# A change to a kernel

A Trainium2 kernel in raw Bass. Each change is traced through the code before it is run; then its result is given, and at the end why.

## The inputs

The reference program's inputs, by name, type and shape:

~~~text
L0_attn_x: float32 [4, 2048, 256]
L0_attn_w_q: float32 [256, 256]
L0_attn_w_k: float32 [256, 256]
L0_attn_w_v: float32 [256, 256]
L0_attn_w_o: float32 [256, 256]
L0_attn_b_o: float32 [256]
L0_ffn_gate_w: float32 [8, 256]
L0_ffn_gate_b: float32 [8]
L0_ffn_w1: float32 [8, 512, 256]
L0_ffn_b1: float32 [8, 512]
L0_ffn_w3: float32 [8, 512, 256]
L0_ffn_b3: float32 [8, 512]
L0_ffn_w2: float32 [8, 256, 256]
L0_ffn_b2: float32 [8, 256]
L0_ffn_sw1: float32 [512, 256]
L0_ffn_sb1: float32 [512]
L0_ffn_sw3: float32 [512, 256]
L0_ffn_sb3: float32 [512]
L0_ffn_sw2: float32 [256, 256]
L0_ffn_sb2: float32 [256]
~~~

## The kernel

This version passes the check below. Parts that the changes do not touch are left out, as marked.

~~~python
from contextlib import ExitStack
import numpy as np
import concourse.bass as bass
from concourse import mybir
P = 128
B, SEQ, D = 4, 2048, 256
T = B * SEQ
H, HD = 16, 16
PREFIX = (224 // 16) ** 2
E, F = 8, 256
KT = D // P
CH = 512
TPC = CH // P
# ... lines 14 to 20 stand in the diff
K_SLOTS = (0, 1, 2, 0, 1, 0)
SROWS = len(Q_SLOTS) * HD
GUARD = 3
KROWS = SROWS + GUARD
MASKED = -1.0e38
VA_W = 32
GREATEST = 3.0e38
ROUTED = 2 * T // CH + E
ROWS = (NCH + ROUTED) * CH
NEC = NCH + ROUTED
# ... lines 31 to 38 left out
I32 = mybir.dt.int32
U32 = mybir.dt.uint32
# ... lines 41 to 47 stand in the diff
        self.sems = []
        ctx.callback(self.end)
# ... lines 50 to 53 left out
    def sb(self, name, shape, dt=F32):
        return self.ctx.enter_context(self.nc.sbuf_tensor(f"{self.name}_{name}", shape, dt))
    def sb2(self, name, shape, dt=F32):
        return [self.sb(f"{name}{s}", shape, dt) for s in range(2)]
    def ps(self, name, shape):
        return self.ctx.enter_context(self.nc.psum_tensor(f"{self.name}_{name}", shape, F32))
    def sem(self, name):
        self.sems.append(self.nc.alloc_semaphore(f"{self.name}_{name}"))
        return self.sems[-1]
    def sem2(self, name):
        return [self.sem(f"{name}{s}") for s in range(2)]
def in_steps(eng, count, step):
# ... lines 66 to 72 left out
    half = count // 2
# ... lines 74 to 82 left out
def in_rounds(eng, count, round_):
    round_(0)
    with eng.Fori(1, count) as it:
        round_(it)
def chunk_of(n, s):
    return bass.ds(n * 2 + s, 1)
def bcast(ap, at, shape):
    return ap.unsqueeze(at).broadcast_to(shape)
def build(nc, x, w_q, w_k, w_v, w_o, b_o, gate_w, gate_b, w1, b1, w3, b3, w2, b2,
          sw1, sb1, sw3, sb3, sw2, sb2, out):
# ... lines 93 to 100 stand in the diff
    rows_out = dram("rows_out", (ROWS, D))
    w_scr = dram("w_scr", (E + 1, P, WROW))
    x_ch = x.rearrange("b (c j p) d -> (b c) p j d", j=TPC, p=P)
    out_ch = out.rearrange("b (c j p) d -> (b c) p j d", j=TPC, p=P)
    ctx_ch = ctx_scr.rearrange("(c j p) d -> c p j d", j=TPC, p=P)
    rin_ch = rows_in.rearrange("(c j p) d -> c p j d", j=TPC, p=P)
    rout_ch = rows_out.rearrange("(c j p) d -> c p j d", j=TPC, p=P)
    with ExitStack() as whole:
        keep = Phase(nc, whole, "keep")
        ident = keep.sb("ident", [P, P])
# ... lines 111 to 130 left out
def prepare_weights(nc, ident, power, minus_one, heads_of, wqkv, wo, gw, w_q, w_k, w_v, w_o, gate_w,
                    w1, b1, w3, b3, w2, b2, sw1, sb1, sw3, sb3, sw2, sb2, w_scr, guard):
    with ExitStack() as ctx:
        ph = Phase(nc, ctx, "prep")
        raw = ph.sb("raw", [P, 4, KT, D])
        graw = ph.sb("graw", [E, D])
        zeros = ph.sb("zeros", [P, SEQ // 2])
# ... lines 138 to 142 left out
        iz = ph.sem("identity_zeroed")
        loaded = ph.sem("weights_loaded")
        turned = ph.sem("weights_transposed")
        hi_done = ph.sem("hi_done")
        lo_done = ph.sem("lo_done")
        zeroed = ph.sem("scratch_zeroed")
        e_loaded = ph.sem2("expert_loaded")
        e_turned = ph.sem("expert_bank_transposed")
        e_copied_a = ph.sem("expert_bank_copied_by_scalar")
        e_copied_v = ph.sem("expert_bank_copied_by_vector")
        e_stored = ph.sem2("expert_stored")
        dst = [(wqkv, 0), (wqkv, 1), (wqkv, 2), (wo, 0)]
        def half(pair, which, m):
            buf, at = pair
            return buf[which][:, :, at * D:(at + 1) * D]
        def sources(e):
            if e is None:
                return sw1, sb1, sw3, sb3, sw2, sb2
            pick = lambda w: w[bass.ds(e, 1)].rearrange(
                "a r c -> (a r) c" if len(w.shape) == 3 else "a r -> (a r)")
            return tuple(pick(w) for w in (w1, b1, w3, b3, w2, b2))
        with nc.Block() as block:
            @block.gpsimd
            def _(pool):
                nc.gpsimd.memset(ident[:], 0.0).then_inc(iz, 1)
                nc.gpsimd.memset(power[:], -0.5).then_inc(made, 1)
                nc.gpsimd.memset(minus_one[:], -1.0).then_inc(made, 1)
                nc.gpsimd.memset(zeros[:], 0.0).then_inc(made, 1)
# ... lines 171 to 174 left out
                for m in range(4):
                    at = m * (P // HD)
                    own = heads_of[:, m, at:at + P // HD]
                    nc.gpsimd.memset(own, 1.0).then_inc(iz, 1)
                    pool.wait_ge(iz, 3 + 3 * m)
                    nc.gpsimd.affine_select(out=own, in_=own, compare_op=ALU.is_ge, fill=0.0, base=0,
                                            pattern=[[-HD, P // HD]], channel_multiplier=1).then_inc(iz, 1)
                    pool.wait_ge(iz, 4 + 3 * m)
                    nc.gpsimd.affine_select(out=own, in_=own, compare_op=ALU.is_ge, fill=0.0, base=HD - 1,
# ... lines 184 to 192 stand in the diff
                for m, w in enumerate((w_q, w_k, w_v, w_o)):
                    sp.dma_start(raw[:, m], w.rearrange("(o p) i -> p o i", p=P)).then_inc(loaded, 16)
                sp.dma_start(graw[:], gate_w).then_inc(loaded, 16)
                def load(e, n, s):
                    a1, c1, a3, c3, a2, c2 = sources(e)
                    sp.wait_ge(e_stored[s], n * 16)
                    for i, w in enumerate((a1, a3)):
                        for par in range(2):
                            sp.dma_start(ein[s][:, i * FB + 2 * par:i * FB + 2 * par + 2, :],
                                         w.rearrange("(o p two) d -> two p o d", p=P, two=2)[par])\
                                .then_inc(e_loaded[s], 16)
                    sp.dma_start(ein[s][:, 2 * FB:, :], a2.rearrange("(o p) f -> p o f", p=P))\
                        .then_inc(e_loaded[s], 16)
                    for i, c in enumerate((c1, c3)):
                        for par in range(2):
                            with nc.allow_non_contiguous_dma(reason="a few biases, one to a partition"):
                                sp.dma_start(eout[s][:, WM + i * FB + 2 * par:WM + i * FB + 2 * par + 2],
                                             c.rearrange("(o p two) -> two p o", p=P, two=2)[par])\
                                    .then_inc(e_loaded[s], 16)
                    sp.dma_start(eout[s][:, WM + 2 * FB:], bcast(c2, 0, [P, D])).then_inc(e_loaded[s], 16)
# ... lines 213 to 217 left out
            def _(pe):
                pe.wait_ge(made, 4)
                for m in range(4):
                    pe.wait_ge(loaded, 16 * 5)
                    if m >= 3:
                        pe.wait_ge(lo_done, m - 2)
                    for k in range(KT):
                        for o in range(KT):
                            last = nc.tensor.transpose(pt[m % 3][:, k * D + o * P:k * D + (o + 1) * P],
                                                       raw[:, m, o, k * P:(k + 1) * P], ident[:])
                    last.then_inc(turned, 1)
                pe.wait_ge(lo_done, 2)
                for k in range(KT):
                    last = nc.tensor.transpose(pt[1][:, k * E:(k + 1) * E], graw[:, k * P:(k + 1) * P],
                                               ident[0:E, 0:E])
                last.then_inc(turned, 1)
                def turn(n, s, banks):
                    pe.wait_ge(e_loaded[s], (n + 1) * 160)
                    for i in range(5):
# ... lines 237 to 240 left out
                        if i < 4:
                            w, k = i // 2, i % 2
                            for o in range(FB):
                                last = nc.tensor.transpose(pe5[i][:, o * P:(o + 1) * P],
                                                           ein[s][:, w * FB + o, k * P:(k + 1) * P], ident[:])
                        else:
                            for k in range(KT):
                                for o in range(KT):
                                    last = nc.tensor.transpose(
# ... lines 250 to 311 left out
def transposes(nc, psum, src, ident):
    for k in range(KT):
        for j in range(TPC):
            last = nc.tensor.transpose(psum[:, k, j * P:(j + 1) * P], src[:, j, k * P:(k + 1) * P], ident[:])
    return last
PARTS3 = ((0, 0), (0, 1), (1, 0))
def product(nc, psum, left, right, lsl, rsl):
    steps = [(k, a, b) for k in range(KT) for a, b in PARTS3]
    for i, (k, a, b) in enumerate(steps):
        last = nc.tensor.matmul(psum, left[a][:, k, lsl], right[b][:, k, rsl],
                                start=(i == 0), stop=(i == len(steps) - 1))
    return last
def project(nc, ident, power, minus_one, heads_of, norms, wqkv, x_ch, qk_parts, va_scr):
    with ExitStack() as ctx:
        ph = Phase(nc, ctx, "proj")
# ... lines 327 to 333 left out
        shift = ph.sb2("shift", [P, TPC])
        xt = [[ph.sb(f"xt{s}_{h}", [P, KT, CH], F32R) for h in ("hi", "lo")] for s in range(2)]
# ... lines 336 to 342 stand in the diff
        x_loaded, x_normed = ph.sem2("x_loaded"), ph.sem2("x_normed")
        stats_done, mv_done = ph.sem2("stats_done"), ph.sem2("mv_done")
        stats_seen, mv_seen = ph.sem("stats_seen"), ph.sem("mv_seen")
# ... lines 346 to 348 left out
        q_done, v_done = ph.sem2("qk_product_done"), ph.sem2("v_product_done")
        q1, qr1, q2, q3 = (ph.sem2(f"q_{n}") for n in ("part1", "rest1", "part2", "part3"))
# ... lines 351 to 358 stand in the diff
            @block.sync
            def _(sp):
                def load(n, s):
                    sp.wait_ge(x_normed[s], n * TPC)
                    sp.dma_start(xin[s][:], x_ch[chunk_of(n, s)].rearrange("a p j d -> p (a j) d"))\
                        .then_inc(x_loaded[s], 16)
                def step(at):
                    n, s = at(0)
                    if not at(-1):
                        load(0, 0)
                        load(0, 1)
                        load(1, 0)
                    if at(3):
                        load(*at(3))
                    sp.wait_ge(q3[s], n * 2 + 2)
                    for side in range(2):
                        for part in range(3):
# ... lines 376 to 395 stand in the diff
                in_pairs(pool, NCH, step)
            @block.tensor
            def _(pe):
                def turn(n, s):
# ... lines 400 to 406 left out
                    transposes(nc, psT, xn[s], ident).then_inc(turned[s], 1)
                def step(n, s, nxt, prv):
# ... lines 409 to 411 left out
                    for side in range(2):
                        if s == 1:
                            pe.wait_ge(squared[0], n * 2 + side + 1)
                        else:
                            pe.wait_ge(squared[1], n * 2)
                        for m in range(2):
                            at = (2 * side + m) * P
                            last = product(nc, psP[side][:, m * CH:(m + 1) * CH], wqkv, xt[s],
                                           slice(at, at + P), slice(0, CH))
                        last.then_inc(q_done[s], 1)
# ... lines 422 to 430 stand in the diff
                    last.then_inc(v_done[s], 1)
                    if nxt is not None:
# ... lines 433 to 436 left out
                    for m in range(4):
                        last = nc.tensor.matmul(psT[0:2 * H, 0, :], heads_of[:, m], square[:, m],
                                                start=(m == 0), stop=(m == 3))
                    last.then_inc(summed[s], 1)
                in_pairs(pe, NCH, step)
            @block.scalar
            def _(act):
# ... lines 444 to 446 left out
                def normalize(n, s):
                    act.wait_ge(shift_done[s], n + 1)
                    act.wait_ge(turned[s], n)
                    for j in range(TPC):
                        nc.scalar.activation(xn[s][:, j], xin[s][:, j], ACT.Identity, bias=shift[s][:, j:j + 1],
                                             scale=rstd[s][:, j:j + 1]).then_inc(x_normed[s], 1)
                def step(n, s, nxt, prv):
# ... lines 454 to 460 left out
                    for side in range(2):
                        act.wait_ge(q_done[s], n * 2 + side + 1)
# ... lines 463 to 468 left out
                    for side in range(2):
                        act.wait_ge(qr1[s], n * 2 + side + 1)
# ... lines 471 to 476 left out
            def _(dve):
# ... lines 478 to 490 left out
                def step(n, s, nxt, prv):
# ... lines 492 to 499 left out
                    for side in range(2):
                        dve.wait_ge(q1[s], n * 2 + side + 1)
                        V.tensor_tensor(rest[side][:], psP[side][:].rearrange("p (m t) -> p m t", m=2),
                                        qk[s][:, 0, 2 * side:2 * side + 2], ALU.subtract).then_inc(qr1[s], 1)
# ... lines 504 to 506 left out
                        measure(n + 1, s)
                    for side in range(2):
# ... lines 509 to 519 stand in the diff
SAFE = 40.0
def find_maxima(nc, ident, norms, qk_parts, guard):
    with ExitStack() as ctx:
        ph = Phase(nc, ctx, "max")
        greatest = ph.sb("greatest", [2 * H, 1])
        row = ph.sb("row", [1, 2 * H])
        bounds = ph.sb("bounds", [1, H])
# ... lines 527 to 529 left out
        qs = ph.sb("qs", [SROWS, SEQ], BF16)
        ks = ph.sb("ks", [SROWS, SEQ], BF16)
        identb = ph.sb("identb", [P, P], BF16)
        tri = ph.sb("tri", [P, P], BF16)
        pre = ph.sb("pre", [P, P], BF16)
        top = ph.sb("top", [P, SEQ // P])
        minus = ph.sb("minus", [P, SEQ // P])
        rest = ph.sb("rest", [SEQ // P, 2, P])
        part = ph.sb("part", [SEQ // P, GUARD, P], BF16)
        pss = ph.ps("scores", [P, SEQ])
        pst = ph.ps("turned", [P, P])
        zeroed, made = ph.sem("masks_zeroed"), ph.sem("masks_made")
# ... lines 542 to 557 stand in the diff
            @block.vector
            def _(dve):
# ... lines 560 to 562 left out
                V.tensor_copy(row[:], pst[0:1, 0:2 * H]).then_inc(step, 1)
                dve.wait_ge(step, 2)
                V.tensor_tensor(bounds[:], row[:, 0:H], row[:, H:], ALU.mult).then_inc(step, 1)
# ... lines 566 to 568 left out
                V.tensor_scalar(flagf[:], bound[:], SAFE * SAFE * HD, None, ALU.is_gt).then_inc(step, 1)
# ... lines 570 to 572 left out
            def _(pe):
                pe.wait_ge(step, 1)
                nc.tensor.transpose(pst[0:1, 0:2 * H], greatest[:], ident[0:2 * H, 0:2 * H]).then_inc(row_turned, 1)
            @block.gpsimd
            def _(pool):
                nc.gpsimd.memset(identb[:], 0.0).then_inc(zeroed, 1)
                nc.gpsimd.memset(tri[:], 0.0).then_inc(zeroed, 1)
                nc.gpsimd.memset(pre[:], 0.0).then_inc(zeroed, 1)
                pool.wait_ge(zeroed, 3)
                nc.gpsimd.affine_select(out=identb[:], in_=identb[:], compare_op=ALU.not_equal, fill=1.0,
                                        base=0, pattern=[[-1, P]], channel_multiplier=1).then_inc(made, 1)
                left = PREFIX - P
                nc.gpsimd.affine_select(out=tri[:], in_=tri[:], compare_op=ALU.is_ge, fill=MASKED,
                                        base=0, pattern=[[-1, P]], channel_multiplier=1).then_inc(made, 1)
                nc.gpsimd.affine_select(out=pre[:, left:], in_=pre[:, left:], compare_op=ALU.is_ge, fill=MASKED,
                                        base=-left, pattern=[[-1, P - left]], channel_multiplier=1)\
                    .then_inc(made, 1)
        with nc.Block() as block:
# ... lines 591 to 609 stand in the diff
                        masked = (t + 1) * P > PREFIX
                        pe.wait_ge(tops, n * QT + t + 1)
                        for c in range(0, keys, CH):
                            end = min(c + CH, keys)
                            diagonal = masked and end == keys
                            last = nc.tensor.matmul(pss[:, c:end], qs[:, t * P:(t + 1) * P], ks[:, c:end],
                                                    start=True, stop=not diagonal)
                            if diagonal:
                                mask = pre if t * P < PREFIX else tri
                                last = nc.tensor.matmul(pss[:, keys - P:keys], identb[:], mask[:],
                                                        start=False, stop=True)
                        last.then_inc(scored, 1)
                    pe.wait_ge(negated, n + 1)
                    nc.tensor.transpose(pst[0:QT, :], minus[:], ident[:]).then_inc(minus_turned, 1)
                all_heads(pe, head)
            @block.vector
# ... lines 626 to 632 stand in the diff
                        V.tensor_reduce(top[:, t:t + 1], pss[:, 0:keys], AX_X, ALU.max).then_inc(tops, 1)
                    dve.wait_ge(tops, n * QT + QT + 1)
                    V.tensor_scalar(minus[:], top[:], -1.0, None, ALU.mult).then_inc(negated, 1)
                    dve.wait_ge(minus_turned, n + 1)
                    dve.wait_ge(stored, n * 16 * GUARD + 1)
                    V.tensor_copy(part[:, 0], pst[0:QT, :]).then_inc(cut, 1)
                    dve.wait_ge(cut, n * 5 + 1)
                    V.tensor_tensor(rest[:, 0], pst[0:QT, :], part[:, 0], ALU.subtract).then_inc(cut, 1)
                    dve.wait_ge(cut, n * 5 + 2)
                    V.tensor_copy(part[:, 1], rest[:, 0]).then_inc(cut, 1)
                    dve.wait_ge(cut, n * 5 + 3)
                    V.tensor_tensor(rest[:, 1], rest[:, 0], part[:, 1], ALU.subtract).then_inc(cut, 1)
                    dve.wait_ge(cut, n * 5 + 4)
                    V.tensor_copy(part[:, 2], rest[:, 1]).then_inc(cut, 1)
# ... lines 647 to 656 stand in the diff
    for c in range(BCH):
        diagonal = TPC * c
        for kt in range(diagonal):
            yield c, ((kt, 0, 0),), 0
        yield c, ((diagonal, 0, 0),), 0
        if c == 0:
            assert P < PREFIX < 2 * P
            yield c, ((1, 0, 0),), 0
            yield c, ((2, 2 * P, 2 * P), (3, 3 * P, P)), P
        else:
            yield c, ((diagonal + 1, P, P), (diagonal + 3, 3 * P, 0)), 0
# ... lines 668 to 674 stand in the diff
COPY = VALUES
TURN = VALUES + 1
FINISH = VALUES + 1
# ... lines 678 to 725 stand in the diff
            def here(g, it, lag):
                u = g - lag
                if u < 0:
                    return None if isinstance(it, int) and it == 0 else (u + nb, it - 1)
                return (u, it)
            def round_(it):
                for g in range(nb):
                    work(lambda lag: here(g, it, lag))
            round_(0)
            with eng.Fori(1, rounds) as it:
# ... lines 736 to 738 left out
        def so_far(it, per, more):
            return max(0, it * per + more) if isinstance(it, int) else it * per + more
        def ended(at):
            return (end_of[at[0]], at[1]) if at and at[0] in end_of else None
        with nc.Block() as block:
            @block.gpsimd
            def _(pool):
                nc.gpsimd.memset(tri[:], 1.0).then_inc(ones, 1)
                nc.gpsimd.memset(pre[:], 1.0).then_inc(ones, 1)
                pool.wait_ge(ones, 2)
                nc.gpsimd.affine_select(out=tri[:], in_=tri[:], compare_op=ALU.is_ge, fill=0.0,
                                        base=0, pattern=[[1, P]], channel_multiplier=-1).then_inc(made, 1)
                left = PREFIX - P
                nc.gpsimd.affine_select(out=pre[:, 0:P + left], in_=pre[:, 0:P + left], compare_op=ALU.is_gt, fill=0.0,
                                        base=left, pattern=[[0, P + left]], channel_multiplier=-1).then_inc(made, 1)
                nc.gpsimd.affine_select(out=pre[:, P + left:], in_=pre[:, P + left:], compare_op=ALU.is_ge,
                                        fill=0.0, base=left, pattern=[[1, P - left]],
                                        channel_multiplier=-1).then_inc(made, 1)
                nc.gpsimd.memset(zeros[:], 0.0).then_inc(z_made, 1)
                def store(b, q, k, n):
# ... lines 759 to 770 stand in the diff
                with pool.Fori(1, B) as b:
                    with pool.Fori(0, half) as q:
                        round_(b, q, b * half + q)
                for s in range(2):
# ... lines 775 to 857 stand in the diff
                        scores(*earlier(0))
                    if ended(earlier(TURN)):
# ... lines 860 to 863 left out
            @block.scalar
# ... lines 865 to 875 stand in the diff
                stream(act, work)
# ... lines 877 to 898 stand in the diff
                    dve.wait_ge(o_turned, so_far(it, nk, k - 1))
# ... lines 900 to 911 stand in the diff
                        finish(*ended(earlier(FINISH)))
# ... lines 913 to 917 left out
def attention_out(nc, ident, power, minus_one, wo, gw, b_o, x_ch, ctx_ch, x1_scr, rin_ch, logits):
    with ExitStack() as ctx:
        ph = Phase(nc, ctx, "out")
# ... lines 921 to 939 left out
        b_loaded = ph.sem("bias_loaded")
# ... lines 941 to 946 left out
        stats_seen, mv_seen = ph.sem("stats_seen"), ph.sem("mv_seen")
# ... lines 948 to 1140 left out
        ph = Phase(nc, ctx, "route")
# ... lines 1142 to 1148 left out
        which = ph.sb("which", [P, NT, 8], U32)
# ... lines 1150 to 1154 left out
        before = ph.sb("before", [P, P])
# ... lines 1156 to 1159 left out
        at = ph.sb("at", [P, NT, E])
# ... lines 1161 to 1173 left out
        made, zeroed, loaded = ph.sem("made"), ph.sem("zeroed"), ph.sem("loaded")
        by_token = ph.sem("logits_by_token")
        step, exped, counted = ph.sem("vector_steps"), ph.sem("exp_done"), ph.sem("counted")
# ... lines 1177 to 1269 left out
        ph = Phase(nc, ctx, "moe")
# ... lines 1271 to 1323 left out
                def load(n, s):
                    sp.wait_ge(turned[s], n)
                    sp.dma_start(xin[s][:], rin_ch[chunk_of(n, s)].rearrange("a p j d -> p (a j) d"))\
                        .then_inc(x_loaded[s], 16)
                    sp.wait_ge(w_lo[s], n * 2)
                    sp.wait_ge(w_bias[s], n)
                    e = sp.value_load(expert_of[0:1, chunk_of(n, s)], min_val=0, max_val=E)
                    sp.dma_start(wraw[s][:], w_scr[bass.ds(e, 1)].rearrange("a p w -> (a p) w"))\
                        .then_inc(w_loaded[s], 16)
# ... lines 1333 to 1503 left out
        ph = Phase(nc, ctx, "comb")
# ... lines 1505 to 1515 left out
        loaded, gathered, copied = ph.sem2("loaded"), ph.sem2("gathered"), ph.sem2("index_copied")
        w_copied = ph.sem2("weights_copied")
        first, second = ph.sem2("first_added"), ph.sem2("second_added")
# ... lines 1519 to 1547 left out
                def load(n, s):
                    sp.wait_ge(done[s], n)
                    sp.dma_start(sh[s][:], rout_ch[chunk_of(n, s)].rearrange("a p j d -> p (a j) d"))\
                        .then_inc(loaded[s], 16)
                    sp.dma_start(x1[s][:], x1_scr[chunk_of(n, s)].rearrange("a p j d -> p (a j) d"))\
                        .then_inc(loaded[s], 16)
# ... lines 1554 to 1594 left out
def kernel(**inputs):
# ... lines 1596 to 1599 left out
    for name in _INS:
        a = np.ascontiguousarray(inputs[name])
        arrays[name] = a
        args.append(nc.dram_tensor(name, a.shape, mybir.dt.from_np(a.dtype), kind="ExternalInput").ap())
    args.append(nc.dram_tensor("out", (B, SEQ, D), F32, kind="ExternalOutput").ap())
# ... lines 1605 to 1607 left out
~~~

## The check

Each version is built for the chip and then run in the instruction-level simulator with its race detector on. The run must end, and the outputs must be finite and agree with the reference within bounds. A version can fail by a data race, a semaphore race, a deadlock, NaN or inf, wrong values, a read of memory that it has not written, or a refusal by the build. The simulator fills memory that was never written with NaN and refuses most reads of bytes that still belong to an earlier tile.

## Change 1, to the kernel above

~~~diff
--- before.py
+++ after.py
@@ -14,7 +14,8 @@
 NCH = T // CH
 BCH = SEQ // CH
 NT = T // P
-PAIRS = H // 2
+TEAM = 4
+TEAMS = H // TEAM
 EPS = 1e-5
 ALPHA, LIMIT = 1.702, 7.0
 Q_SLOTS = (0, 0, 0, 1, 1, 2)
@@ -41,7 +42,7 @@
 ALU = mybir.AluOpType
 ACT = mybir.ActivationFunctionType
 AX_X = mybir.AxisListType.X
-assert NEC % 2 == 0 and ROUTED * CH % (P * B * PAIRS // 2) == 0
+assert NEC % 2 == 0 and ROUTED * CH % (P * B * TEAMS) == 0
 class Phase:
     def __init__(self, nc, ctx, name):
         self.nc, self.ctx, self.name = nc, ctx, name
@@ -93,8 +94,8 @@
     def dram(name, shape, dt=F32):
         return nc.dram_tensor(name, shape, dt, kind="Internal").ap()
     qk_parts = dram("qk_parts", (NCH, 2, 3, D, CH), BF16)
-    va_scr = dram("va_scr", (NCH, PAIRS, P, TPC * 2 * VA_W))
-    guard = dram("guard", (B, PAIRS, GUARD, 2, SEQ), BF16)
+    va_scr = dram("va_scr", (NCH, TEAMS, P, TPC * TEAM * VA_W))
+    guard = dram("guard", (B, TEAMS, GUARD, TEAM, SEQ), BF16)
     ctx_scr = dram("ctx_scr", (T, D))
     x1_scr = dram("x1_scr", (NCH, P, TPC, D))
     rows_in = dram("rows_in", (ROWS, D))
@@ -184,9 +185,9 @@
                                             pattern=[[HD, P // HD]], channel_multiplier=-1).then_inc(iz, 1)
                 pool.wait_ge(iz, 2 + 3 * 4)
                 pool.wait_ge(made, 4)
-                rows = B * PAIRS * GUARD
+                rows = B * TEAMS * GUARD
                 pool.dma_start(guard.rearrange("b q g h t -> (b q g) h t"),
-                               bcast(zeros[0:rows, :].bitcast(BF16), 1, [rows, 2, SEQ])).then_inc(zeroed, 16)
+                               bcast(zeros[0:rows, :].bitcast(BF16), 1, [rows, TEAM, SEQ])).then_inc(zeroed, 16)
                 pool.wait_ge(zeroed, 16)
             @block.sync
             def _(sp):
@@ -336,7 +337,7 @@
         qk = ph.sb2("qk", [P, 3, 4, CH], BF16)
         square = ph.sb("square", [P, 4, CH], BF16)
         rest = ph.sb2("rest", [P, 2, CH])
-        va = ph.sb2("va", [P, PAIRS, TPC, 2, VA_W])
+        va = ph.sb2("va", [P, TPC, H, VA_W])
         psT = ph.ps("psT", [P, KT, CH])
         psP = [ph.ps(f"psP{i}", [P, 2 * CH]) for i in range(3)]
         cleared = ph.sem("values_cleared")
@@ -351,8 +352,6 @@
         v_copied = ph.sem2("v_copied")
         squared, summed, bounded = ph.sem2("squared"), ph.sem2("norms_summed"), ph.sem2("norms_bounded")
         qk_stored, v_stored = ph.sem2("qk_stored"), ph.sem2("v_stored")
-        def v_psum(h):
-            return psP[2][:].rearrange("p (j q h d) -> p h q j d", j=TPC, q=PAIRS, h=2)[:, h]
         def after(n):
             return not (isinstance(n, int) and n == NCH // 2 - 1)
         with nc.Block() as block:
@@ -376,20 +375,22 @@
                             sp.dma_start(
                                 qk_parts[chunk_of(n, s), side, part].rearrange("a (h r) t -> r (a h) t", r=P),
                                 qk[s][:, part, 2 * side:2 * side + 2, :]).then_inc(qk_stored[s], 16)
-                    sp.wait_ge(v_copied[s], n * 2 + 2)
-                    sp.dma_start(va_scr[chunk_of(n, s)].rearrange("a q p w -> p (a q) w"),
-                                 va[s][:].rearrange("p q j h w -> p q (j h w)")).then_inc(v_stored[s], 16)
+                    sp.wait_ge(v_copied[s], n + 1)
+                    for team in range(TEAMS):
+                        sp.dma_start(va_scr[chunk_of(n, s), team].rearrange("a p (j w) -> p (a j) w", j=TPC),
+                                     va[s][:, :, team * TEAM:(team + 1) * TEAM].rearrange("p j h w -> p j (h w)"))\
+                            .then_inc(v_stored[s], 16)
                 in_steps(sp, NCH, step)
                 for s in range(2):
                     sp.wait_ge(qk_stored[s], NCH // 2 * 96)
-                    sp.wait_ge(v_stored[s], NCH // 2 * 16)
+                    sp.wait_ge(v_stored[s], NCH // 2 * 16 * TEAMS)
             @block.gpsimd
             def _(pool):
                 for s in range(2):
                     nc.gpsimd.memset(va[s][:], 0.0).then_inc(cleared, 1)
                 pool.wait_ge(cleared, 2)
                 for s in range(2):
-                    nc.gpsimd.memset(va[s][:, :, :, :, 0:1], 1.0).then_inc(cleared, 1)
+                    nc.gpsimd.memset(va[s][:, :, :, 0:1], 1.0).then_inc(cleared, 1)
                 def step(n, s, nxt, prv):
                     inverse_roots(nc, pool, power, s, mv, std, rstd, mv_done, mv_seen, std_done, rstd_done, n)
                     offsets(nc, pool, minus_one, s, mv, negated, rstd, shift, negated_done, rstd_done, shift_done, n)
@@ -422,9 +423,9 @@
                     if nxt is not None:
                         turn(*nxt)
                     if s == 1:
-                        pe.wait_ge(v_copied[0], n * 2 + 2)
+                        pe.wait_ge(v_copied[0], n + 1)
                     else:
-                        pe.wait_ge(v_copied[1], n * 2)
+                        pe.wait_ge(v_copied[1], n)
                     for j in range(TPC):
                         last = product(nc, psP[2][:, j * D:(j + 1) * D], xt[s], wqkv, slice(j * P, (j + 1) * P),
                                        slice(2 * D, 3 * D))
@@ -509,11 +510,11 @@
                         dve.wait_ge(q2[s], n * 2 + side + 1)
                         V.tensor_tensor(qk[s][:, 2, 2 * side:2 * side + 2], rest[side][:],
                                         qk[s][:, 1, 2 * side:2 * side + 2], ALU.subtract).then_inc(q3[s], 1)
-                    dve.wait_ge(v_stored[s], n * 16)
+                    dve.wait_ge(v_stored[s], n * 16 * TEAMS)
                     dve.wait_ge(cleared, 4)
                     dve.wait_ge(v_done[s], n + 1)
-                    for h in range(2):
-                        V.tensor_copy(va[s][:, :, :, h, 1:1 + HD], v_psum(h)).then_inc(v_copied[s], 1)
+                    V.tensor_copy(va[s][:, :, :, 1:1 + HD].rearrange("p j h d -> p (j h) d"),
+                                  psP[2][:].rearrange("p (g d) -> p g d", d=HD)).then_inc(v_copied[s], 1)
                     if nxt is None:
                         bound(n, s)
                 in_pairs(dve, NCH, step)
@@ -542,16 +543,16 @@
         step, row_turned = ph.sem("bound_steps"), ph.sem("row_turned")
         loaded, scored, tops, negated = (ph.sem(n) for n in ("head_loaded", "scores_ready", "maxima", "negated"))
         minus_turned, cut, stored = (ph.sem(n) for n in ("maxima_turned", "parts_cut", "parts_stored"))
-        HEADS = 2 * B * PAIRS
+        HEADS = B * H
         QT = SEQ // P
         LOADS = 2 * len(Q_SLOTS)
         def all_heads(eng, head):
             needed = eng.value_load(flag[0:1, 0:1], min_val=0, max_val=1)
             with eng.If(needed > 0):
                 with eng.Fori(0, B) as b:
-                    with eng.Fori(0, PAIRS) as pair:
-                        for h in range(2):
-                            head(b, pair, h, b * H + pair * 2 + h)
+                    with eng.Fori(0, TEAMS) as team:
+                        for h in range(TEAM):
+                            head(b, team, h, b * H + team * TEAM + h)
                 if eng is nc.scalar:
                     eng.wait_ge(stored, HEADS * 16 * GUARD + 1)
         with nc.Block() as block:
@@ -591,19 +592,19 @@
             @block.sync
             def _(sp):
                 sp.sem_inc(stored, 1)
-                def head(b, pair, h, n):
+                def head(b, team, h, n):
                     sp.wait_ge(scored, n * QT + 1)
                     for side, buf, slots in ((0, qs, Q_SLOTS), (1, ks, K_SLOTS)):
                         for i, p in enumerate(slots):
                             sp.dma_start(
                                 buf[i * HD:(i + 1) * HD].rearrange("r (c t) -> r c t", c=BCH),
-                                qk_parts[bass.ds(b * BCH, BCH), side, p, bass.ds(pair * 2 * HD + h * HD, HD), :]
+                                qk_parts[bass.ds(b * BCH, BCH), side, p, bass.ds(team * TEAM * HD + h * HD, HD), :]
                                 .rearrange("c r t -> r c t")).then_inc(loaded, 16)
                 all_heads(sp, head)
             @block.tensor
             def _(pe):
                 pe.sem_inc(scored, 1)
-                def head(b, pair, h, n):
+                def head(b, team, h, n):
                     pe.wait_ge(loaded, (n + 1) * 16 * LOADS)
                     for t in range(QT):
                         keys = max((t + 1) * P, PREFIX)
@@ -626,7 +627,7 @@
             def _(dve):
                 V = nc.vector
                 dve.sem_inc(tops, 1)
-                def head(b, pair, h, n):
+                def head(b, team, h, n):
                     for t in range(QT):
                         keys = max((t + 1) * P, PREFIX)
                         dve.wait_ge(scored, n * QT + t + 2)
@@ -647,10 +648,10 @@
                 all_heads(dve, head)
             @block.scalar
             def _(act):
-                def head(b, pair, h, n):
+                def head(b, team, h, n):
                     act.wait_ge(cut, n * 5 + 5)
                     for g in range(GUARD):
-                        act.dma_start(guard[bass.ds(b, 1), bass.ds(pair, 1), g, h].rearrange(
+                        act.dma_start(guard[bass.ds(b, 1), bass.ds(team, 1), g, h].rearrange(
                             "a q (t p) -> t (a q p)", p=P), part[:, g]).then_inc(stored, 16)
                 all_heads(act, head)
 def units():
@@ -668,7 +669,7 @@
             yield c, ((diagonal + 2, 2 * P, 2 * P),), 2 * P
 UNITS = list(units())
 LAST_UNIT = {c: max(i for i, u in enumerate(UNITS) if u[0] == c) for c in range(BCH)}
-PER_GROUP = 2
+HALVES = TEAM // 2
 SBUFS = 3
 PBUFS = 4
 VALUES = 2
@@ -678,48 +679,41 @@
 def attend(nc, ident, qk_parts, va_scr, guard, ctx_ch, rows_in):
     with ExitStack() as ctx:
         ph = Phase(nc, ctx, "att")
-        qs = ph.sb2("qs", [KROWS, 2, SEQ], BF16)
-        ks = ph.sb2("ks", [KROWS, 2, SEQ], BF16)
-        va = ph.sb2("va", [P, SEQ // P, 2 * VA_W])
-        prob = [ph.sb(f"prob{i}", [P, PER_GROUP, 2, CH]) for i in range(PBUFS)]
+        qs = ph.sb2("qs", [KROWS, TEAM, SEQ], BF16)
+        ks = ph.sb2("ks", [KROWS, TEAM, SEQ], BF16)
+        va = ph.sb2("va", [P, SEQ // P, TEAM * VA_W])
+        prob = [ph.sb(f"prob{i}", [P, TEAM, CH]) for i in range(PBUFS)]
         osb = ph.sb2("osb", [P, CH])
-        rden = ph.sb2("rden", [P, 2 * TPC])
-        cout = ph.sb2("cout", [P, TPC, 2 * HD])
-        pick = ph.sb("pick", [P, 2, HD + 1])
+        rden = ph.sb2("rden", [P, TPC * TEAM])
+        cout = ph.sb2("cout", [P, TPC, TEAM * HD])
         tri = ph.sb("tri", [P, P])
         pre = ph.sb("pre", [P, 2 * P])
-        rounds = B * PAIRS // 2
-        ZR = ROUTED * CH // P // rounds
+        rounds = B * TEAMS // 2
+        ZR = ROUTED * CH // P // (2 * rounds)
         zeros = ph.sb("zeros", [P, ZR * D])
         z_made, z_stored = ph.sem("zeros_made"), ph.sem("zero_rows_stored")
         pss = [ph.ps(f"scores{i}", [P, 2, CH]) for i in range(SBUFS)]
         pso = [ph.ps(f"out{i}", [P, CH]) for i in range(2)]
         made, ones = ph.sem("masks_made"), ph.sem("masks_filled")
-        picked = ph.sem("pick_made")
         loaded = ph.sem2("heads_loaded")
         scored, exped, masked, used = (ph.sem(n) for n in ("scores_ready", "probs_ready", "probs_masked", "probs_used"))
         o_copied, o_turned = ph.sem("out_copied"), ph.sem("out_turned")
         inverted, c_done = ph.sem("denominators_inverted"), ph.sem("context_done")
         stored = ph.sem2("context_stored")
         nu = len(UNITS)
-        ng = nu // PER_GROUP
-        nb = 2 * ng
+        nb = 2 * nu
         nk = 2 * BCH
-        LOADS = 4 * len(Q_SLOTS) + 2
-        end_of = {s * ng + LAST_UNIT[c] // PER_GROUP: s * BCH + c for s in range(2) for c in range(BCH)}
-        def members(g):
-            s, j = divmod(g, ng)
-            return s, [(i, g * PER_GROUP + i, j * PER_GROUP + i) for i in range(PER_GROUP)]
+        LOADS = 2 * TEAM * len(Q_SLOTS) + 2
+        end_of = {s * nu + LAST_UNIT[c]: s * BCH + c for s in range(2) for c in range(BCH)}
         def masks(g):
+            c, blocks, _ = UNITS[g % nu]
             found = []
-            for place, _, i in members(g)[1]:
-                c, blocks, _ = UNITS[i]
-                for kt, _, at in blocks:
-                    if kt * P < PREFIX:
-                        if c == 0 and (kt + 1) * P > PREFIX:
-                            found.append((place, at, pre))
-                    elif c * TPC <= kt:
-                        found.append((place, at, tri))
+            for kt, _, at in blocks:
+                if kt * P < PREFIX:
+                    if c == 0 and (kt + 1) * P > PREFIX:
+                        found.append((at, pre))
+                elif c * TPC <= kt:
+                    found.append((at, tri))
             return found
         masked_by = [sum(len(masks(e)) for e in range(g + 1)) for g in range(nb)]
         def stream(eng, work):
@@ -759,12 +753,12 @@
                     s, c = k // BCH, k % BCH
                     pool.wait_ge(c_done, n * nk + k + 1)
                     pool.dma_start(
-                        ctx_ch[bass.ds(b * BCH + c, 1), :, :, bass.ds((q * 2 + s) * 2 * HD, 2 * HD)]
+                        ctx_ch[bass.ds(b * BCH + c, 1), :, :, bass.ds((q * 2 + s) * TEAM * HD, TEAM * HD)]
                         .rearrange("a p j d -> p (a j) d"), cout[k % 2][:]).then_inc(stored[k % 2], 16)
                 def round_(b, q, n):
                     for k in range(nk):
                         store(b, q, k, n)
-                half = PAIRS // 2
+                half = TEAMS // 2
                 round_(0, 0, 0)
                 with pool.Fori(1, half) as q:
                     round_(0, q, q)
@@ -775,83 +769,79 @@
                     pool.wait_ge(stored[s], rounds * BCH * 16)
             @block.sync
             def _(sp):
-                def load(b, n, pair, s):
+                def load(b, n, team, s):
                     if not isinstance(n, int):
-                        sp.wait_ge(used, (n - 1) * nb + (s + 1) * ng)
+                        sp.wait_ge(used, (n - 1) * nb + (s + 1) * nu)
                     for side, buf, slots in ((0, qs, Q_SLOTS), (1, ks, K_SLOTS)):
                         for i, part in enumerate(slots):
-                            for h in range(2):
+                            for h in range(TEAM):
                                 sp.dma_start(
                                     buf[s][i * HD:(i + 1) * HD, h].rearrange("r (c t) -> r c t", c=BCH),
-                                    qk_parts[bass.ds(b * BCH, BCH), side, part, bass.ds(pair * 2 * HD + h * HD, HD), :]
+                                    qk_parts[bass.ds(b * BCH, BCH), side, part,
+                                             bass.ds(team * TEAM * HD + h * HD, HD), :]
                                     .rearrange("c r t -> r c t")).then_inc(loaded[s], 16)
-                    sp.dma_start(qs[s][SROWS:KROWS], guard[bass.ds(b, 1), bass.ds(pair, 1)].rearrange(
+                    sp.dma_start(qs[s][SROWS:KROWS], guard[bass.ds(b, 1), bass.ds(team, 1)].rearrange(
                         "a q g h t -> (a q g) h t")).then_inc(loaded[s], 16)
                     sp.dma_start(va[s][:].rearrange("p (c j) w -> p c (j w)", c=BCH),
-                                 va_scr[bass.ds(b * BCH, BCH), bass.ds(pair, 1)].rearrange(
+                                 va_scr[bass.ds(b * BCH, BCH), bass.ds(team, 1)].rearrange(
                                      "c q p w -> p (c q) w")).then_inc(loaded[s], 16)
                 sorted_rows = rows_in[NCH * CH:, :].rearrange("(n p r) d -> n p (r d)", p=P, r=ZR)
                 def zero_rows(n):
                     sp.dma_start(sorted_rows[bass.ds(n, 1)].rearrange("n p w -> p (n w)"), zeros[:])\
                         .then_inc(z_stored, 16)
                 def batch(b, first):
-                    with sp.Fori(first, PAIRS // 2) as q:
+                    with sp.Fori(first, TEAMS // 2) as q:
                         for s in range(2):
-                            load(b, b * (PAIRS // 2) + q, q * 2 + s, s)
-                        zero_rows(b * (PAIRS // 2) + q)
+                            load(b, b * (TEAMS // 2) + q, q * 2 + s, s)
+                            zero_rows(b * TEAMS + q * 2 + s)
                 for s in range(2):
                     load(0, 0, s, s)
                 sp.wait_ge(z_made, 1)
-                zero_rows(0)
+                for s in range(2):
+                    zero_rows(s)
                 batch(0, 1)
                 with sp.Fori(1, B) as b:
                     batch(b, 0)
-                sp.wait_ge(z_stored, 16 * rounds)
+                sp.wait_ge(z_stored, 16 * 2 * rounds)
             @block.tensor
             def _(pe):
                 pe.wait_ge(made, 3 + 2)
-                pe.wait_ge(picked, 5)
                 def scores(g, it):
-                    s, units_here = members(g)
-                    for place, u, i in units_here:
-                        c, blocks, _ = UNITS[i]
-                        if i == 0:
-                            pe.wait_ge(loaded[s], (it + 1) * 16 * LOADS)
-                        pe.wait_ge(exped, so_far(it, nb * PER_GROUP, u - SBUFS + 1))
-                        for h in range(2):
-                            for kt, q0, at in blocks:
+                    s, i = divmod(g, nu)
+                    c, blocks, _ = UNITS[i]
+                    if i == 0:
+                        pe.wait_ge(loaded[s], (it + 1) * 16 * LOADS)
+                    for half in range(HALVES):
+                        u = g * HALVES + half
+                        pe.wait_ge(exped, so_far(it, nb * HALVES, u - SBUFS + 1))
+                        for kt, q0, at in blocks:
+                            for h in range(2):
                                 last = nc.tensor.matmul(pss[u % SBUFS][:, h, at:at + CH - q0],
-                                                        ks[s][:, h, kt * P:(kt + 1) * P],
-                                                        qs[s][:, h, c * CH + q0:(c + 1) * CH], start=True, stop=True)
+                                                        ks[s][:, half * 2 + h, kt * P:(kt + 1) * P],
+                                                        qs[s][:, half * 2 + h, c * CH + q0:(c + 1) * CH],
+                                                        start=True, stop=True)
                         last.then_inc(scored, 1)
                 def values(g, it):
-                    s, units_here = members(g)
-                    pe.wait_ge(exped, (it * nb + g + 1) * PER_GROUP)
+                    s, i = divmod(g, nu)
+                    c, blocks, _ = UNITS[i]
+                    k = s * BCH + c
+                    pe.wait_ge(exped, (it * nb + g + 1) * HALVES)
                     if masks(g):
                         pe.wait_ge(masked, it * masked_by[-1] + masked_by[g])
-                    for b in range(2):
-                        for place, u, i in units_here:
-                            c, blocks, _ = UNITS[i]
-                            if b >= len(blocks):
-                                continue
-                            kt, q0, at = blocks[b]
-                            k = s * BCH + c
-                            if kt == 0:
-                                pe.wait_ge(c_done, so_far(it, nk, k - 1))
-                            for h in range(2):
-                                to = (place * 2 + h) * VA_W
-                                last = nc.tensor.matmul(pso[k % 2][to:to + VA_W, q0:],
-                                                        va[s][:, kt, h * VA_W:(h + 1) * VA_W],
-                                                        prob[g % PBUFS][:, place, h, at:at + CH - q0],
-                                                        start=(kt < PER_GROUP), stop=(i > LAST_UNIT[c] - PER_GROUP),
-                                                        skip_group_check=True)
+                    if blocks[0][0] == 0:
+                        pe.wait_ge(c_done, so_far(it, nk, k - 1))
+                    for kt, q0, at in blocks:
+                        for h in range(TEAM):
+                            strip = slice(h * VA_W, (h + 1) * VA_W)
+                            last = nc.tensor.matmul(pso[k % 2][strip, q0:], va[s][:, kt, strip],
+                                                    prob[g % PBUFS][:, h, at:at + CH - q0], start=(kt == 0),
+                                                    stop=(i == LAST_UNIT[c]), skip_group_check=True)
                     last.then_inc(used, 1)
                 def turn(k, it):
                     pe.wait_ge(o_copied, it * nk + k + 1)
                     for j in range(TPC):
-                        last = nc.tensor.matmul(pso[k % 2][:, j * 2 * (HD + 1):(j + 1) * 2 * (HD + 1)],
-                                                osb[k % 2][:, j * P:(j + 1) * P],
-                                                pick[:].rearrange("p h w -> p (h w)"), start=True, stop=True)
+                        last = nc.tensor.transpose(pso[k % 2][:, j * P:(j + 1) * P],
+                                                   osb[k % 2][:, j * P:(j + 1) * P], ident[:])
                     last.then_inc(o_turned, 1)
                 def work(earlier):
                     if earlier(0):
@@ -865,11 +855,13 @@
             def _(act):
                 def probabilities(g, it):
                     act.wait_ge(used, so_far(it, nb, g - PBUFS + 1))
-                    for place, u, i in members(g)[1]:
-                        first = UNITS[i][2]
-                        act.wait_ge(scored, it * nb * PER_GROUP + u + 1)
-                        nc.scalar.activation(prob[g % PBUFS][:, place, :, first:], pss[u % SBUFS][:, :, first:],
-                                             ACT.Exp, scale=HD ** -0.5).then_inc(exped, 1)
+                    first = UNITS[g % nu][2]
+                    for half in range(HALVES):
+                        u = g * HALVES + half
+                        act.wait_ge(scored, it * nb * HALVES + u + 1)
+                        nc.scalar.activation(prob[g % PBUFS][:, half * 2:half * 2 + 2, first:],
+                                             pss[u % SBUFS][:, :, first:], ACT.Exp, scale=HD ** -0.5)\
+                            .then_inc(exped, 1)
                 def work(earlier):
                     if earlier(0):
                         probabilities(*earlier(0))
@@ -877,22 +869,16 @@
             @block.vector
             def _(dve):
                 V = nc.vector
-                V.memset(pick[:], 0.0).then_inc(picked, 1)
-                dve.wait_ge(picked, 1)
-                for tile in range(4):
-                    at = tile * VA_W
-                    V.tensor_copy(pick[at:at + VA_W, tile % 2], ident[at:at + VA_W, at:at + HD + 1])\
-                        .then_inc(picked, 1)
                 for s in range(2):
                     V.memset(ks[s][SROWS:KROWS], 1.0).then_inc(made, 1)
                 dve.wait_ge(made, 3 + 2)
                 def cross(g, it):
                     if masks(g):
-                        dve.wait_ge(exped, (it * nb + g + 1) * PER_GROUP)
-                    for place, at, mask in masks(g):
+                        dve.wait_ge(exped, (it * nb + g + 1) * HALVES)
+                    for at, mask in masks(g):
                         w = mask.shape[1]
-                        block = prob[g % PBUFS][:, place, :, at:at + w]
-                        V.scalar_tensor_tensor(block, block, GREATEST, bcast(mask[:], 1, [P, 2, w]),
+                        block = prob[g % PBUFS][:, :, at:at + w]
+                        V.scalar_tensor_tensor(block, block, GREATEST, bcast(mask[:], 1, [P, TEAM, w]),
                                                op0=ALU.min, op1=ALU.mult).then_inc(masked, 1)
                 def copy(k, it, e):
                     dve.wait_ge(used, it * nb + e + 1)
@@ -900,12 +886,12 @@
                     V.tensor_copy(osb[k % 2][:], pso[k % 2][:]).then_inc(o_copied, 1)
                 def finish(k, it):
                     dve.wait_ge(o_turned, it * nk + k + 1)
-                    o = pso[k % 2][:, 0:2 * TPC * (HD + 1)].rearrange("p (g w) -> p g w", w=HD + 1)
+                    o = pso[k % 2][:].rearrange("p (g w) -> p g w", w=VA_W)
                     V.reciprocal(rden[k % 2][:], o[:, :, 0]).then_inc(inverted, 1)
                     dve.wait_ge(stored[k % 2], so_far(it, BCH * 16, k // 2 * 16))
                     dve.wait_ge(inverted, it * nk + k + 1)
-                    V.tensor_tensor(cout[k % 2][:].rearrange("p j (h d) -> p (j h) d", h=2), o[:, :, 1:],
-                                    rden[k % 2][:].unsqueeze(2).broadcast_to([P, 2 * TPC, HD]),
+                    V.tensor_tensor(cout[k % 2][:].rearrange("p j (h d) -> p (j h) d", h=TEAM), o[:, :, 1:1 + HD],
+                                    rden[k % 2][:].unsqueeze(2).broadcast_to([P, TPC * TEAM, HD]),
                                     ALU.mult).then_inc(c_done, 1)
                 def work(earlier):
                     if ended(earlier(FINISH)):
~~~

### Trace

1. Hunks in order.
- Constants: `PAIRS` goes; `TEAM = 4`, `TEAMS = 4`. The row assert changes.
- DRAM `va_scr`, `guard`: head grouping of four.
- Prepare: the zero-fill of `guard` over `rows`.
- Project: `va` becomes `[P, TPC, H, VA_W]`; `v_psum` goes; four value stores per chunk on `v_stored`; one copy per chunk on `v_copied`; `cleared` memset slice.
- Maxima: loops over team and four h; `guard` and `qk_parts` indices.
- Attend: `qs`, `ks`, `va` double; `prob`, `rden`, `cout` reshape; `pick`, `picked`, `members` go; counters use `nu`, `nb`, `HALVES`; zero-row indexing; values in one strip per head; `turn` becomes a transpose; masks cover four heads; `finish` reads 32-wide groups.

2. Constants. `NCH` is 16 and `ROUTED` is 40, so routed rows are 20480. 128\*4\*4 = 2048 divides them. `ZR` = 160 // 16 = 10, and `sorted_rows` has 20480/1280 = 16 blocks. Initial calls use 0 and 1. `batch(0, 1)` has q = 1 and gives 2, 3. For b = 3, `b * TEAMS + q * 2 + s` gives 12 to 15. Each block is written once; the end wait 16\*2\*8 = 256 equals 16 DMAs.

3. Guard fill. `rows` = 4\*4\*3 = 48. `zeros[0:48]` holds 1024 fp32, or 2048 BF16 values, broadcast over four: `[48, 4, 2048]`, the destination's shape. Shapes agree.

4. Value layout in project. The destination `va[s][:, :, :, 1:1 + HD]` merges j (step 512) and h (step 32, count 16); 16\*32 = 512, so the merge is legal. The source has 1024/16 = 64 groups ordered j, head. Column j\*256 + head\*16 + d lands at j, head, 1+d. VectorE may read PSUM, and the output is fp32 in SBUF. The ones column is still head column 0, and columns 17 to 31 stay zero by the memset behind `cleared` 4.

5. Do all `v_copied` waits follow the halved increment? The printed ones are sync `n + 1`, tensor `n + 1` on slot 0 for s = 1, and `n` on slot 1 for s = 0. First trip: chunk 0 waits 0; chunk 1 waits for slot 0 to reach 1, after chunk 0's copy. Middle trip, n = 4, s = 0: slot 1 must reach 4, so chunk 7 is copied. Last, n = 7, s = 1: slot 0 must reach 8. `psP[2]` is never overwritten before its copy.

6. Stores: each team moves `[P, 4, 128]` on both sides. Four DMAs add 64, and the vector waits `n * 16 * TEAMS` before rewriting `va[s]`. That is the full count of everything issued for this slot, so the mixing of partial DMA increments that the Trainium skill's DMA page warns of cannot satisfy it early. End: 8\*64 = 512 per slot, matching.

7. Maxima. n = `b * H + team * TEAM + h` runs 0 to 63 without gaps, and `HEADS` is 64. The `qk_parts` row is head\*16. `guard[..., g, h]` leaves (1, 1, SEQ), turned into `[16, 128]`. These match `part[:, g]`. The per-head waits in n therefore keep their arithmetic.

8. Attend space per partition: `qs` and `ks` 65536, `va` 16384, `prob` 4\*8192 = 32768, `osb` 4096, `rden` 128, `cout` 2048, masks 1536, `zeros` 10240: 132736 bytes. The kept buffers are partly left out, but the visible use of `wqkv` hi/lo suggests 12288 and `wo` 4096; there is wide room below 208 KiB. PSUM: three two-bank scores and two one-bank outputs, eight banks.

9. Loads. 2\*6\*4 + 2 = 50 = `LOADS`. `va_scr` gives `[P, 4, 512]`, each 512 being j, h, w; `va[s]` reads kt = 4c+j and strip h\*32. Guard gives `[3, 4, 2048]` at rows 96 to 98. Overwrite: for n = 1, s = 0 the wait is `used` ≥ 36, all values of the first team; s = 1 waits 72. Scores of those units precede their values through `exped`, so `qs` and `ks` are free too.

10. Units: c = 0 has 3, then 7, 11, 15; `nu` = 36, `nb` = 72, ends at 2, 9, 20, 35 and 36 more for s = 1. Score slots: u = 2g+half, slot u%3, wait u-2. At u = 3, `exped` ≥ 1 frees slot 0. Next round, 144%3 = 0 keeps the slots aligned. Prob slots: g = 4 waits `used` ≥ 1, and 72%4 = 0. Last g = 71 waits 68, so g = 67 is used.

11. Score coverage: does exp read unwritten columns? c = 0's last unit writes 256:512 and 128:256, with `first` = 128. A later split unit writes 128:512 and 0:128, with `first` 0. The final one writes and reads from 256. Each h has its own bank in `pss`. Nothing unwritten is read.

12. Masks. g = 1: kt = 1 gives `pre` over 0:256; kt = 0 gives none. g = 2: two tri masks at 256 and 128, disjoint. g = 3 and g = 4 (kt 0 and 1, c = 1) give none. `cross` waits for both halves by `(it * nb + g + 1) * HALVES`, so all four heads exist; `[P, 4, w]` matches on all operands, all in SBUF and all starting at partition 0. `values` waits the cumulative `masked_by[g]`.

13. Accumulation. Strip h writes output partitions 32h to 32h+31 with stationary `va[s][:, kt, strip]`, M = 32. Four `start=True` matmuls at kt = 0 hit one bank. Does one clear another? The skill's PSUM page bounds the clear to bank × written quadrant, and each strip is exactly one quadrant. kt = 0 has q0 = 0, covering all 512 columns; later partial blocks add. Two `stop=True` blocks in the last unit are harmless to the accumulation, and `skip_group_check=True` is given. All matmuls use the full 128 rows, so no different row tiles meet in the bank.

14. Output bank reuse. k = 0 ends at g = 2, copied at stream position 4, turned and finished at 5. k = 1 begins values at position 5 in the other bank. k = 2 begins at 12 and waits `c_done` ≥ 1. Tightest: k = 3 ends at 35, finish at 38; k = 5 begins g = 39, position 41, waiting `c_done` ≥ 4. Across rounds, k = 7 finishes at the next round's position 2; k = 1 starts at 5 waiting 8. Each wait is met by earlier work. The bodies that place `copy` and `cross` are partly left out; their lags cannot be checked here.

15. Turn. `osb` is fully written by the copy, and `o_copied` precedes the overwrite of `pso[k % 2]`. Four fp32 transposes of `[P, P]` write 512 fp32 columns, one bank; input and output are both fp32. Position p, j\*128 + h\*32 + w. `finish` groups by 32, so g = 4j+h, 16 groups; column 0 is the denominator and 1:17 the context. `rden` has 16 and `cout` is `[P, 4, 64]`, split into 16 groups. The removed `picked` wait guarded only `pick`; `ident` is built in the earlier prepare block.

16. Context stores: four heads are 64 columns at (2q+s)\*64, ending at 256. Per round each `stored` slot gets 64; 8 rounds give 512 = `rounds * BCH * 16`. The vector wait (it\*64 + k//2\*16) frees `cout[k % 2]`.

17. Deadlock check at position g: scores wait for the first half of g-1; that exp needs `used` ≥ g-4, while the tensor queue has already issued values through g-3. There is slack. The half order of tensor and scalar agrees.

18. Weighing: no fault was found in shapes, counters, banks or space. The riskiest new access is the four-strip accumulation followed by a whole-bank transpose; quadrant-wise clearing and `pe.wait_ge(o_copied, it * nk + k + 1)` close it. Residual risk lies in left-out lines that may name removed helpers or hold the lags. The forecast is a pass.

Verdict before the run: it passes the check (chance of passing: 88 in 100).

### Result

The version failed with a data race.

~~~text
RaceCondition: Single-core race (core 0)
WRITE(att_qs0) without proper synchronization with prior op READ(att_qs0) which is PE instruction #1164, but this WRITE is only synchronized with PE instructions through #1159. The current op is SDMA packets on HWDGE queue of SP (qSPDynamicHW) engines 0,1,2,3,4,5,6,7,8,9,10,11,12,13,14,15 (#373 on engine 0).
Prior Instruction I-4142 :  PE Matmult wait:S[att_probs_ready]>=0 out=[dt.float32@att_scores2_set:[[1024, 128], [1, 512]]] in=[dt.bfloat16@att_qs0_set:[[8192, 99], [1, 512]], dt.bfloat16@att_ks0_set+128:[[8192, 99], [1, 128]]] start_tensor_calc=True stop_tensor_calc=True tile_size=(128, 128) tile_position=(0, 0) 
Current Instruction I-3616 :  SP DMACopy out=[dt.bfloat16@att_qs0_set:[[8192, 16], [512, 4], [1, 512]]] in=[dt.bfloat16@qk_parts_set+65536:[[512, 16], [786432, 4], [1, 512]]] queue=qSPDynamicHW mode=Copy oob_is_err=True cce_op=AluOpType.bypass single_packet=False ant_dge_precooked=True  update:S[att_heads_loaded0]+=16
~~~

## Trying a fix

The read is PE #1164: `qs0` columns 0:512 with `ks0` at key 128 into `scores2`, so unit 1, u = 2, first round. The write, an SP DMA, puts `qk_parts` at offset 65536 = 2 * 64 * 512 into `qs[0]`: team 2, from `batch(0, 1)`, ordered after PE only through #1159. `TEAMS // 2` is 2, so `sp.Fori(1, 2)` has one trip. The constant source offset shows that q is most likely the plain integer 1. Then n = 1 is an int and `if not isinstance(n, int)` skips the `used` wait meant to be skipped only for n = 0. Removing `PAIRS // 2` = 4 set it off. The repair must wait `used` >= 36 and 72 at n = 1. Pool's one-trip loop waits unconditionally, and `here` and `so_far` already handle integers.

~~~diff
--- before.py
+++ after.py
@@ -771,5 +771,5 @@
             def _(sp):
                 def load(b, n, team, s):
-                    if not isinstance(n, int):
+                    if not (isinstance(n, int) and n == 0):
                         sp.wait_ge(used, (n - 1) * nb + (s + 1) * nu)
                     for side, buf, slots in ((0, qs, Q_SLOTS), (1, ks, K_SLOTS)):
~~~

At n = 1 the load of slot 0 now waits for `used` 36 and slot 1 for 72. Each count follows the last values of its team, which follow their exps and scores, so `qs`, `ks` and `va` are free. The two n = 0 loads stay unblocked, so no deadlock arises: neither count depends on a second-round load. No space or count changes. The remaining risk is a later fault hidden by this early race, including one in lines left out. Chance of passing: 88 in 100.

The patched version passed the check.

The pass confirms the cause: with the wait issued at n = 1 the race is gone. The patch changes the program only where `n` is a nonzero plain integer, so the pass also shows that `n`, and with it `q`, was one on that single trip. The patched version was not run on a chip. The patch cures the fault, skipping the wait only for n = 0, and gives up nothing. The forecast's "neither count depends on a second-round load" is false: `used` ≥ 72 needs values that the tensor queue issues after `scores` of g = 0, it = 1, and so after slot 0's second load. That load waits for 36 and is issued first, so no deadlock follows.

## Why change 1 failed

The deciding point is that the one-trip `sp.Fori(1, 2)` yields a plain integer. The builder's code is not printed, but message and repair together show it for this loop. Before the change `Fori(1, 4)` had three trips and, as that kernel passed, a loop value, so the wait was issued. A chip would be harmed: the Trainium skill's overview says engines are unsynchronized, and nothing else orders SP's DMA behind these matmuls.

The trace in hindsight. Step 9 is wrong: "for n = 1, s = 0 the wait is `used` ≥ 36". Its "s = 1 waits 72" is wrong for the same trip and the same reason. It computed the threshold of a wait without asking whether `if not isinstance(n, int)` lets it be issued at n = 1. Step 2 had already run `batch(0, 1)` and found only q = 1, so the single trip was on the page. The guard distinguishes build-time integers from loop values, so the changed trip count should have been tested against it.

Step 9 did not look at `loaded` either: without the wait, team 2's increments can help meet team 0's `loaded[0]` ≥ 800 (a likely further effect, not run). In the patched version those increments come after the values that followed that wait, so they cannot. Step 18 named the wrong riskiest place. Step 10's `nu` = 36 and `nb` = 72, on which the restored wait rests, hold.

To carry over. When a change shrinks a `Fori` range to one trip, check every `isinstance(n, int)` guard fed by its index: the index may be a plain integer, and a wait behind the guard then vanishes.
